# A change to a kernel

A Trainium2 kernel in raw Bass. Each change is traced through the code before it is run; then its result is given, and at the end why.

## The inputs

The reference program's inputs, by name, type and shape:

~~~text
x: float32 [16, 128, 256]
ctx_1024: float32 [16, 128, 256]
mask_1x1xSxS2_ik0: int32 [1, 1, 128, 128]
mask_BxS2_bk0: bool [16, 128]
L0_xattn_wq_w: float32 [256, 256]
L0_xattn_wq_b: float32 [256]
L0_xattn_wk_w: float32 [256, 256]
L0_xattn_wk_b: float32 [256]
L0_xattn_wv_w: float32 [256, 256]
L0_xattn_wv_b: float32 [256]
L0_xattn_out_w: float32 [256, 256]
L0_xattn_out_b: float32 [256]
L0_ffn_w_gate: float32 [8, 256]
L0_ffn_w1: float32 [8, 256, 128]
L0_ffn_w2: float32 [8, 128, 256]
L0_ffn_w3: float32 [8, 256, 128]
L0_ffn_sw1: float32 [256, 256]
L0_ffn_sw2: float32 [256, 256]
L0_ffn_sw3: float32 [256, 256]
L0_ffn_expert_bias: float32 [8]
L1_ffn_router_kernel_DE: float32 [256, 8]
L1_ffn_kernel_gating_EDF: float32 [8, 256, 512]
L1_ffn_kernel_up_EDF: float32 [8, 256, 512]
L1_ffn_kernel_down_EFD: float32 [8, 512, 256]
L2_xattn_Wq: float32 [256, 256]
L2_xattn_bq: float32 [256]
L2_xattn_Wk: float32 [256, 256]
L2_xattn_bk: float32 [256]
L2_xattn_Wv: float32 [256, 256]
L2_xattn_bv: float32 [256]
L2_xattn_Wo: float32 [256, 256]
L2_xattn_bo: float32 [256]
L2_ffn_kernel: float32 [256, 256]
L2_ffn_bias: float32 [256]
L2_ffn_a: float32 [256, 16]
L2_ffn_b: float32 [16, 256]
L3_xattn_Wk1: float32 [256, 256]
L3_xattn_Wq1: float32 [256, 256]
L3_xattn_Wv1: float32 [256, 256]
L3_xattn_Wk2: float32 [256, 256]
L3_xattn_Wq2: float32 [256, 256]
L3_xattn_Wv2: float32 [256, 256]
L3_xattn_W1: float32 [256, 256]
L3_xattn_b1: float32 [256]
L3_xattn_W2: float32 [256, 256]
L3_xattn_b2: float32 [256]
L3_xattn_gamma: float32 [256]
L3_xattn_beta: float32 [256]
L3_ffn_gate_w: float32 [8, 256]
L3_ffn_w1: float32 [8, 1024, 256]
L3_ffn_w2: float32 [8, 256, 1024]
L3_ffn_w3: float32 [8, 1024, 256]
~~~

## The kernel

This version passes the check below. Parts that the changes do not touch are left out, as marked.

~~~python
from contextlib import ExitStack
import concourse.bass as bass
from concourse import mybir
P = 128
TILES = 16
T = 4
GROUPS = TILES // T
STREAMS = 2
TS = T // STREAMS
FIRST = TILES - T
D = 256
KC = D // P
H = 16
HD = D // H
# ... lines 15 to 21 stand in the diff
HID0 = 128
E0 = 10
PAIR = E0 // 2 - 1
VW = HD + 1
HIDS = {1: 512, 3: 1024}
# ... lines 27 to 33 left out
ALU = mybir.AluOpType
ACT = mybir.ActivationFunctionType
AX = mybir.AxisListType.X
# ... lines 37 to 43 stand in the diff
    def __init__(self):
# ... lines 45 to 51 stand in the diff
                b = ACC[self.acc % len(ACC)]
                self.acc += 1
            else:
                b = RING[self.ring % len(RING)]
                self.ring += 1
            table[key] = (b, self.done[b], per[b])
            per[b] += 1
        plan = {key: (b, base, per[b], k) for key, (b, base, k) in table.items()}
        for b in range(8):
            self.done[b] += turns * per[b]
        return plan
def job(plan, key, turn):
    b, base, per, k = plan[key]
    return b, turn * per + (base + k + 1)
class Waits:
    def __init__(self, engine):
        self.engine = engine
        self.plan = None
    def at_least(self, sem, plan, key, turn, more):
# ... lines 71 to 74 left out
        if self.had.get(b, -1) < base + k + more:
            self.had[b] = base + k + more
            self.engine.wait_ge(sem[b], n + more)
        return b
STEPS = {"phase1": 160, "routed": 1, "layer1": 96, "phase3": 133, "last": 16}
def build(nc, ins, out):
    x_in, ctx_in, mask_qk, mask_bk = ins["x"], ins["ctx"], ins["mask_qk"], ins["mask_bk"]
    bp = BankPlan()
# ... lines 83 to 96 left out
    for i in range(T + 3):
        if i < T:
            ffn_steps.append(("up", i))
        if 2 <= i < T + 2:
            ffn_steps.append(("hT", i - 2))
        if i >= 3:
            ffn_steps.append(("down", i - 3))
    for s, i in ffn_steps:
        k1.append(("acc", "y", i) if s == "down" else (s, i))
    l1_keys = [("xT3", 0), ("xT3", 1), ("lg1",), ("rk",)]
    j1 = bp.phase(k1, 1)
    k1f = []
    for key in k1:
        if key == ("xT1", 0):
            k1f += l1_keys[0:3]
        k1f.append(key)
        if key == ("lg",):
            k1f.append(("rk",))
    jf = bp.phase(k1f, GROUPS - 1)
    jr0 = bp.phase([("cnt",), ("gt",)], 1)
# ... lines 117 to 146 stand in the diff
                  ("xT7",)):
        for u in range(STREAMS):
            k3 += [(n, u) for n in names]
    front3 = [(n, u) for u in range(STREAMS) for n in ("cT", "k2", "v2")]
    j3f = bp.phase(front3, 1)
# ... lines 152 to 160 stand in the diff
            return ctx.enter_context(nc.sbuf_tensor(name, shape, dt))
        sems = {}
        def sem(name):
            if name not in sems:
                sems[name] = ctx.enter_context(nc.semaphore(name))
            return sems[name]
        bank = [ctx.enter_context(nc.psum_tensor(f"bank{b}", [P, 512], F32)) for b in range(8)]
        bank_full = [sem(f"bank_full{b}") for b in range(8)]
        bank_empty = [sem(f"bank_empty{b}") for b in range(8)]
        xs_dram = nc.dram_tensor("expert_rows_in", ((SPARE + 1) * SLOT, D), F32, kind="Internal").ap()
        ys_dram = nc.dram_tensor("expert_rows_out", ((SPARE + 1) * SLOT, D), F32, kind="Internal").ap()
        X = sb("x_stream", [P, TILES * D])
        ident = sb("ident", [P, P])
# ... lines 174 to 198 left out
        BIG = sb("work", [P, 12288])
# ... lines 200 to 215 left out
        xT = sb("norm_cols", [P, KC, T * P])
        AO = sb("att_rows", [P, T, D])
        aT = sb("att_cols", [P, KC, T * P])
        V0 = sb("v_rows", [P, T, H, VW])
        SCORE_BIAS = sb("score_bias", [P, H, P])
        EXTRA = sb("extra", [P, 3072])
# ... lines 222 to 246 left out
        tile_e = sb("tile_expert", [1, MOE_TILES], I32)
# ... lines 248 to 260 left out
        WB = [BIG[:, 6144 * u:6144 * (u + 1)] for u in range(2)]
# ... lines 262 to 264 left out
        S16 = EXTRA[:, 0:1024].rearrange("p (t h k) -> p t h k", t=T, h=H)
        S16b = EXTRA[:, 1024:2048].rearrange("p (t h k) -> p t h k", t=T, h=H)
        O16 = EXTRA[:, 2048:3072].rearrange("p (t n) -> p t n", t=T)
# ... lines 268 to 272 left out
        GT = BIG[:, 3712:4224]
        SGR = BIG[:, 4224:5248].rearrange("p (t k n) -> p t k n", t=T, k=2)
        HR = BIG[:, 5248:6272].rearrange("p (a n) -> p a n", a=2 * T)
# ... lines 276 to 286 stand in the diff
        V4 = BIG[:, 2048:3072].rearrange("p (t n) -> p t n", t=T)
        V3 = BIG[:, 3072:4096].rearrange("p (t n) -> p t n", t=T)
        k4T = BIG[:, 4096:5120].rearrange("p (c n) -> p c n", c=KC)
# ... lines 290 to 296 left out
        YA = [buf[:, 0:2 * T * D].rearrange("p (a n) -> p a n", n=D) for buf in (EXTRA, BIG)]
# ... lines 298 to 303 left out
        def per_tile(ps, n=D):
            return ps[:, 0:TS * n].rearrange("p (t n) -> p t n", t=TS)
        xstream = lambda g, u: X[:, ds((T * g + TS * u) * D, TS * D)]
        KM = EXTRA[:, 2048:2048 + T * P]
        dist_i = AO[:, 2, 0:P].bitcast(I32)
        flat_i = AO[:, 3, 0:2 * TILES].bitcast(I32)
        DIST = AO[:, 0, 0:P]
        NEG = AO[:, 1, 0:P]
        xg = lambda g, t: X[:, ds((T * g + t) * D, D)]
        xgroup = lambda g: X[:, ds(g * T * D, T * D)].rearrange("p (t n) -> p t n", t=T)
# ... lines 314 to 322 left out
                  (row_bias[:, :, :].rearrange("p a n -> p (a n)"), ins["row_bias"].partition_broadcast(P)),
                  (col_bias[:, :, :], ins["col_bias"])]
# ... lines 325 to 331 stand in the diff
            nk = PAIRBLK[k]
            q = NA[:, t, :].rearrange("p (h d) -> p h d", h=H)
# ... lines 334 to 341 left out
        def _(sp):
            def load_x(g, name):
                sp.dma_start(xgroup(g), x_in[ds(g * T, T), :, :].rearrange("t p n -> p t n")).then_inc(sem(name), 16)
# ... lines 345 to 356 left out
            for i in range(zrows.shape[0]):
                sp.dma_start(zrows[i, :, :].rearrange("p (r d) -> p r d", d=D), rep(ZERO[:, :], ZCHUNK)).then_inc(sem("lists_zeroed"), 16)
            def ctx_loads():
                b, n = job(j1, ("cT", 1), 0)
                sp.wait_ge(bank_full[b], n + 1)
                sp.dma_start(CG[:, :, :], ctx_in[T:2 * T, :, :].rearrange("t p n -> p t n")).then_inc(sem("ctx_loaded"), 16)
                with sp.Fori(1, GROUPS - 1) as g:
                    b, n = job(jf, ("cT", 1), g)
                    sp.wait_ge(bank_full[b], n)
                    sp.dma_start(CG[:, :, :], ctx_in[ds((g + 1) * T, T), :, :].rearrange("t p n -> p t n")).then_inc(sem("ctx_loaded"), 16)
                    sp.wait_ge(sem("normed_l1"), 2 * g)
                    sp.dma_start(CG2[:, :, :], ctx_in[ds(g * T, T), :, :].rearrange("t p n -> p t n")).then_inc(sem("ctx2_loaded"), 16)
                    sp.wait_ge(sem("rows_sent"), 16 * 2 * T * g)
                    sp.sem_inc(sem("norm_rows_free"), 1)
# ... lines 371 to 374 left out
                sp.sem_inc(sem("norm_rows_free"), 1)
                for i in range(yrows.shape[0]):
                    sp.dma_start(yrows[i, :, :].rearrange("p (r d) -> p r d", d=D), rep(ZERO[:, :], ZCHUNK)).then_inc(sem("results_zeroed"), 16)
# ... lines 378 to 425 stand in the diff
            experts(1)
            b, n = job(j3f, ("cT", 1), 0)
            sp.wait_ge(bank_full[b], n + 1)
            sp.dma_start(CG[:, :, :], ctx_in[T:2 * T, :, :].rearrange("t p n -> p t n")).then_inc(sem("ctx_loaded"), 16)
            with sp.Fori(0, GROUPS - 2) as i:
                b, n = job(j3, ("cT", 1), i)
                sp.wait_ge(bank_full[b], n + 1)
                sp.dma_start(CG[:, :, :], ctx_in[ds((i + 2) * T, T), :, :].rearrange("t p n -> p t n")).then_inc(sem("ctx_loaded"), 16)
                sp.wait_ge(sem("rows_sent"), 16 * 2 * T * (i + (GROUPS + 1)))
                sp.sem_inc(sem("norm_rows_free"), 1)
            sp.wait_ge(sem("rows_sent"), 16 * 2 * T * (2 * GROUPS - 1))
            sp.sem_inc(sem("norm_rows_free"), 1)
            sp.wait_ge(sem("tiles_planned"), 2)
            experts(3)
            with sp.Fori(0, GROUPS) as g:
                sp.wait_ge(sem("x_final"), PRIMED + g + 1)
                sp.dma_start(out[ds(g * T, T), :, :].rearrange("t p n -> p t n"), xgroup(g)).then_inc(sem("out_stored"), 16)
            sp.wait_ge(sem("out_stored"), 16 * GROUPS)
        @block.tensor
        def _(pe):
            empties = Waits(pe)
            def fill(plan, g, key):
                b = empties.at_least(bank_empty, plan, key, g, 0)
                return bank[b], b
            def ready(plan, g, key):
                empties.at_least(bank_empty, plan, key, g, 1)
            def mm(o, l, r, a=True, z=True):
                return pe.matmul(o, l, r, start=a, stop=z)
            def turn_rows(plan, g, name, rows):
                for c in range(KC):
# ... lines 456 to 458 left out
                    m.then_inc(bank_full[b], 1)
            def cols(plan, g, name, w, src):
                for m in range(KC):
# ... lines 462 to 464 left out
                    last.then_inc(bank_full[b], 1)
            def rows2(plan, g, name, w, src):
                for a in range(2):
# ... lines 468 to 472 left out
                    last.then_inc(bank_full[b], 1)
            def rows1(plan, g, name, w, src):
                for t in range(T):
# ... lines 476 to 478 left out
                    last.then_inc(bank_full[b], 1)
            def logits(plan, g, name, w, src=xT):
# ... lines 481 to 484 left out
                last.then_inc(bank_full[b], 1)
            def list_ranks(plan, g, turn):
# ... lines 487 to 493 left out
                last.then_inc(bank_full[b], 1)
# ... lines 495 to 500 left out
            def phase1(plan, turn, g, prev):
# ... lines 502 to 514 left out
                for a, i in att_order:
                    t, m, u, w = i // 2, i % 2, i % KB, i % SB
                    if a == "s":
                        pe.wait_ge(sem("k_heads"), UNITS * g + (i + 1))
                        for j in range(2):
                            ps, b = fill(plan, turn, ("s", i, j))
                            mm(ps[:, :].rearrange("p (h k) -> p h k", h=4), qT[:, m, t * P:(t + 1) * P],
                               Kb[:, u, 4 * j:4 * j + 4, :]).then_inc(bank_full[b], 1)
                    elif a == "p":
                        pe.wait_ge(sem("probs"), UNITS * g + (i + 1))
                        for j in range(2):
# ... lines 526 to 528 left out
                            last.then_inc(bank_full[b], 1)
                    else:
# ... lines 531 to 537 left out
                        if m == 1:
                            last.then_inc(bank_full[b_o], 1)
# ... lines 540 to 555 left out
                for s, i in ffn_steps:
                    t, p = i, PAIR
                    if s == "up":
# ... lines 559 to 561 left out
                        last.then_inc(bank_full[b], 1)
                    elif s == "hT":
# ... lines 564 to 567 left out
                        last.then_inc(bank_full[b], 1)
                    else:
# ... lines 570 to 574 left out
                        last.then_inc(bank_full[b], 1)
            def routed_start():
                pe.wait_ge(sem("choices_counted"), 1)
                ps, b = fill(jr0, 0, ("cnt",))
                mm(ps[:, 0:E], ones[:, :], SEL[:, 0, :]).then_inc(bank_full[b], 1)
# ... lines 580 to 585 left out
                last.then_inc(bank_full[b], 1)
                ready(jr0, 0, ("gt",))
            def routed(g):
                pe.wait_ge(sem("pairs_built"), g + 1)
                ps, b = fill(jr, g, ("ow",))
                for t in range(T):
                    last = pe.transpose(ps[:, t * P:(t + 1) * P], OWS[:, t, :], ident[:, :])
                last.then_inc(bank_full[b], 1)
                ready(jr, g, ("ow",))
                for t in range(T):
                    ps, b = fill(jr, g, ("gu", t))
                    mm(ps[:, :], OWT[:, t, :], GT).then_inc(bank_full[b], 1)
                ps, b = fill(jr, g, ("hs",))
                for t in range(T):
                    ready(jr, g, ("gu", t))
                    for k in range(2):
                        last = mm(ps[:, 0:64], HR[:, 2 * t + k, :], OHS[:, 2 * t + k, :], t == 0 and k == 0, t == T - 1 and k == 1)
                last.then_inc(bank_full[b], 1)
            def routed_end():
                ready(jr, GROUPS - 1, ("hs",))
                ps, b = fill(jr1, 0, ("dn",))
# ... lines 607 to 648 stand in the diff
                    for c in range(KC):
                        for t in range(TS):
                            last = pe.transpose(ps[:, (c * TS + t) * P:(c * TS + t + 1) * P], rows[:, u * TS + t, c * P:(c + 1) * P], ident[:, :])
                    last.then_inc(bank_full[b], 1)
                    ready(plan, turn, (name, u))
                def project(name, u, w, src):
                    ps, b = fill(plan, turn, (name, u))
                    for m in range(KC):
                        for c in range(KC):
                            last = mm(ps[:, m * TS * P:(m + 1) * TS * P], w[:, c, m * P:(m + 1) * P], cols_of(src, u)[:, c, :], c == 0, c == KC - 1)
                    last.then_inc(bank_full[b], 1)
                def project_rows(name, u, w, src):
                    ps, b = fill(plan, turn, (name, u))
                    for t in range(TS):
                        for c in range(KC):
                            last = mm(ps[:, t * D:(t + 1) * D], cols_of(src, u)[:, c, t * P:(t + 1) * P], w[:, c, :], c == 0, c == KC - 1)
                    last.then_inc(bank_full[b], 1)
                def scores(name, u, q, k):
# ... lines 667 to 670 left out
                    last.then_inc(bank_full[b], 1)
                def attend(i, u, pname, oname, v):
# ... lines 673 to 676 left out
                    last.then_inc(bank_full[b], 1)
# ... lines 678 to 681 left out
                    last.then_inc(bank_full[b], 1)
# ... lines 683 to 755 left out
                if following is not None:
# ... lines 757 to 759 left out
            for m in range(KC):
                ps, b = fill(pre, 0, ("wab", m))
                mm(ps[:, 0:D], LORA_A[:, m * P:(m + 1) * P], LORA_B[:, :]).then_inc(bank_full[b], 1)
            pe.wait_ge(sem("w0_loaded"), 16 * len(W0))
            phase1(j1, 0, 0, None)
            with pe.Fori(0, GROUPS - 1) as n:
                phase1(jf, n, n + 1, n)
            routed_start()
            with pe.Fori(0, GROUPS) as g:
                routed(g)
            routed_end()
# ... lines 771 to 779 stand in the diff
            with pe.Fori(0, GROUPS - 1) as g:
                phase3(j3, g, g, g + 1)
            phase3(j3e, 0, GROUPS - 1, None)
            all_experts(3)
        @block.scalar
        def _(act):
            fulls = Waits(act)
            def full(plan, g, key):
                b = fulls.at_least(bank_full, plan, key, g, 1)
                return bank[b], b
            def copy_cols(plan, g, name, dst, bias=None):
                for m in range(KC):
                    ps, b = full(plan, g, (name, m))
                    if bias is None:
                        act.activation(dst[:, m, :], ps[:, :], ACT.Copy).then_inc(bank_empty[b], 1)
                    else:
                        act.activation(dst[:, m, :], ps[:, :], ACT.Identity, bias=col_bias[:, bias, m:m + 1]).then_inc(bank_empty[b], 1)
            def phase1(plan, turn, g, prev):
# ... lines 798 to 803 left out
                for n in range(UNITS + 2):
# ... lines 805 to 810 left out
                    if n >= 2:
                        i = n - 2
                        for j in range(2):
                            ps, b = full(plan, turn, ("p", i, j))
                            act.activation(PT[:, i % KB, 4 * j:4 * j + 4, :], ps[:, :].rearrange("p (h k) -> p h k", h=4), ACT.Copy).then_inc(bank_empty[b], 1)
# ... lines 816 to 824 left out
                for i in range(T + 2):
                    if i < T:
                        t, p = i, PAIR
                        ps, b = full(plan, turn, ("up", i))
# ... lines 829 to 831 left out
                    if i >= 2:
                        ps, b = full(plan, turn, ("hT", i - 2))
                        act.activation(HT0[:, (i - 2) % 3, :], ps[:, 0:256], ACT.Copy).then_inc(bank_empty[b], 1)
            def routed(g):
                ps, b = full(jr, g, ("ow",))
                act.activation(OWT, ps[:, :].rearrange("p (t n) -> p t n", t=T), ACT.Copy).then_inc(bank_empty[b], 1)
# ... lines 838 to 840 left out
            def exps16(g):
                act.wait_ge(sem("shifted16"), g + 1)
                act.activation(EXTRA[:, 1024:2048], EXTRA[:, 1024:2048], ACT.Exp).then_inc(sem("probs16"), 1)
            def router_exps(turn):
                act.wait_ge(sem("router_in"), 2 * turn + 1)
# ... lines 846 to 862 stand in the diff
                    act.activation(dst, per_chunk(ps), ACT.Copy).then_inc(bank_empty[b], 1)
                def biased(name, u, dst, bias):
# ... lines 865 to 871 left out
                def turned_probs(name):
                    for u in streams:
                        ps, b = full(plan, turn, (name, u))
                        act.activation(tiles(PT2, u), per_tile(ps, P), ACT.Copy).then_inc(bank_empty[b], 1)
# ... lines 876 to 898 left out
                for u in streams:
                    ps, b = full(plan, turn, ("v3", u))
                    act.activation(tiles(V3, u), per_tile(ps), ACT.Copy).then_inc(bank_empty[b], 1)
# ... lines 902 to 909 left out
                for u in streams:
                    copy("nT", u, cols_of(xT, u))
                if following is not None:
                    front()
                for u in streams:
                    copy("xT7", u, cols_of(xT, u))
# ... lines 916 to 918 left out
            with act.Fori(0, GROUPS - 1) as n:
                phase1(jf, n, n + 1, n)
            with act.Fori(0, GROUPS) as g:
                routed(g)
            exps16(GROUPS - 1)
# ... lines 924 to 932 stand in the diff
                phase3(j3, g, g, g + 1)
            phase3(j3e, 0, GROUPS - 1, None)
            all_experts(3)
        @block.vector
        def _(dve):
# ... lines 938 to 945 left out
            def alone():
                dve.sem_inc(sem("dve_passed"), 1)
            def enter(turn, per):
                turn_of[0], step[1], step[2] = turn, per, 0
            def leave(turns):
# ... lines 951 to 954 left out
            def full(plan, g, key):
                b = fulls.at_least(bank_full, plan, key, g, 1)
                return bank[b], b
            def evacuated(plan, g, key):
                empties.at_least(bank_empty, plan, key, g, 1)
            def tt(o, a, b, op):
                return dve.tensor_tensor(o, a, b, op)
# ... lines 962 to 1001 left out
            def phase1(plan, turn, g, prev):
# ... lines 1003 to 1030 left out
                def norm_out(t):
# ... lines 1032 to 1036 left out
                    tt(AO[:, t, :].rearrange("p (h d) -> p h d", h=H), o[:, :, 0:HD], bc(r, HD), ALU.mult).then_inc(bank_empty[b], 1)
# ... lines 1038 to 1094 left out
                for i in range(T):
                    ps, b = full(plan, turn, ("up", i))
                    dve.wait_ge(sem("silu_rows"), T * g + (i + 1))
                    pair = ps[:, :].rearrange("p (a n) -> p a n", a=2)
# ... lines 1099 to 1106 left out
            def routed_start():
# ... lines 1108 to 1121 left out
                count, begin, end = small[:, 1, 0:E], small[:, 2, 0:E], small[:, 3, 0:E]
                before = cmpa[:, 0:E * E].rearrange("p (i j) -> p i j", i=E)
# ... lines 1124 to 1138 left out
            def routed(g):
# ... lines 1140 to 1143 left out
                tt(OWS.rearrange("p t (k n) -> p (t k) n", k=2), OHS, bc(WV[:, ds(g * 2 * T, 2 * T)], E * E), ALU.mult).then_inc(sem("pairs_built"), 1)
# ... lines 1145 to 1157 left out
            def layer1_scores(g, between=None):
                dve.wait_ge(sem("norm_rows_free"), g + PRIMED)
# ... lines 1160 to 1180 left out
            def both(g, product, total, first, between):
                for i in range(2):
# ... lines 1183 to 1190 left out
                    dve.wait_ge(sem("products"), 4 * g + (first + i + 1))
# ... lines 1192 to 1264 left out
            def plan_tiles():
# ... lines 1266 to 1298 left out
                d(dve.tensor_copy(tile_e[0:1, :], wide[0:1, 3, 0:J]))
                settle()
# ... lines 1301 to 1329 stand in the diff
                settle()
                for t in range(T):
                    d(dve.scalar_tensor_tensor(xg(g, t), YA[u][:, 2 * t, :], CWP[:, 2 * t:2 * t + 1], xg(g, t), ALU.mult, ALU.add))
                settle()
            def phase3(plan, turn, g, following, front_only=False):
# ... lines 1335 to 1393 left out
                dve.wait_ge(sem("norm_rows_free"), g + (PRIMED + GROUPS))
# ... lines 1395 to 1534 left out
            with dve.Fori(0, GROUPS // 2) as i:
                enter(i, STEPS["last"])
                for u in range(2):
                    g = 2 * i + u
                    dve.wait_ge(sem("x_final"), g + PRIMED)
# ... lines 1540 to 1545 left out
                    last.then_inc(sem("x_final"), 1)
            leave(GROUPS // 2)
        @block.gpsimd
        def _(pool):
            def alone():
                pool.sem_inc(sem("pool_passed"), 1)
# ... lines 1552 to 1577 left out
            def gather(g, turn, u=0):
                pool.tensor_copy(IDXP[:, u, :], IDX[:, ds(g * 2 * T, 2 * T)]).then_inc(sem("gather_index"), 1)
# ... lines 1580 to 1585 left out
            def phase1(plan, turn, g, prev):
# ... lines 1587 to 1592 left out
                def spread(i):
# ... lines 1594 to 1597 left out
                    if i >= KB:
                        b, n = job(plan, ("s", i - KB, 1), turn)
                        pool.wait_ge(bank_full[b], n + 1)
# ... lines 1601 to 1639 left out
            def phase3(plan, turn, g, following, front_only=False):
# ... lines 1641 to 1665 left out
                if following is not None:
# ... lines 1667 to 1674 left out
                pool.wait_ge(c, cn[0])
            for b in range(8):
                pool.sem_inc(bank_full[b], 1)
# ... lines 1678 to 1683 stand in the diff
            k(pool.memset(ones[:, :], 1.0))
            k(pool.memset(neg_half[:, :], -0.5))
            k(pool.memset(lower8[:, :, :], 1.0))
# ... lines 1687 to 1695 left out
            k(pool.iota(jrow_i[0:1, :], [[1, MOE_TILES], [0, E]], base=0, channel_multiplier=0))
# ... lines 1697 to 1700 left out
            sel = lambda o, pat, b, cm, fill, op=ALU.is_ge: k(pool.affine_select(out=o, in_=o, pattern=pat, compare_op=op, fill=fill, base=b, channel_multiplier=cm))
# ... lines 1702 to 1712 left out
            pool.affine_select(out=head_of[:, :], in_=head_of[:, :], pattern=[[HD, 8]], compare_op=ALU.is_ge, fill=0.0,
# ... lines 1714 to 1718 left out
            with pool.Fori(0, GROUPS - 1) as n:
                phase1(jf, n, n + 1, n)
            layer1(GROUPS - 1)
# ... lines 1722 to 1735 stand in the diff
                    gather(2 * i + u, 2 * i + (GROUPS + u), u)
_OUT_SHAPE = (TILES, P, D)
def kernel(**inputs):
# ... lines 1739 to 1741 left out
    A = {k: np.asarray(v) for k, v in inputs.items()}
# ... lines 1743 to 1759 left out
    F = "L0_ffn_"
    gate = np.concatenate([A[F + "w1"], A[F + "sw1"].T.reshape(D, 2, HID0).transpose(1, 0, 2)])
    up = np.concatenate([A[F + "w3"], A[F + "sw3"].T.reshape(D, 2, HID0).transpose(1, 0, 2)])
    down = np.concatenate([A[F + "w2"], A[F + "sw2"].T.reshape(2, HID0, D)])
# ... lines 1764 to 1766 left out
    def experts(gate, up, down):
        hid = gate.shape[2]
        gu = np.concatenate([gate, up], axis=2).reshape(E, KC, P, 2 * hid).transpose(0, 2, 1, 3).reshape(E, P, -1)
        dn = down.reshape(E, hid // P, P, D).transpose(0, 2, 1, 3).reshape(E, P, -1)
        return np.concatenate([gu, dn], axis=2)
# ... lines 1772 to 1781 left out
~~~

## The check

Each version is built for the chip and then run in the instruction-level simulator with its race detector on. The run must end, and the outputs must be finite and agree with the reference within bounds. A version can fail by a data race, a semaphore race, a deadlock, NaN or inf, wrong values, a read of memory that it has not written, or a refusal by the build. The simulator fills memory that was never written with NaN and refuses most reads of bytes that still belong to an earlier tile. The race detector takes semaphore waits and drains, with what follows from them, as order. Queue order serves between TensorE's matmuls and transposes, except in the row-tile case below; on another engine it does not order a compute instruction's write after an earlier compute instruction's read, whatever the distance. It also counts as data races, when nothing orders them, two engines on one PSUM bank and 32-partition quadrant, reads included; two matmuls from different row tiles of one tiling mode into one bank and quadrant; and two Pool instructions in which different Q7 cores both read or both write the same 16 partitions, the cores being counted from each operand's start partition. A wait on an engine's compute instruction covers its earlier compute instructions. Most reads of SBUF or PSUM bytes last written under another tensor's name are refused, padding included.

## Change 1, to the kernel above

~~~diff
--- before.py
+++ after.py
@@ -15,7 +15,7 @@
 E = 8
 NTOK = TILES * P
 CAP = NTOK
-SLOT = 256
+SLOT = 128
 REGION = CAP // SLOT
 MOE_TILES = 2 * NTOK // SLOT + E - 1
 SPARE = E * REGION
@@ -37,7 +37,7 @@
 RMAX = bass.bass_isa.ReduceOp.max
 ds = bass.ds
 PRIMED = 2
-PRIMED_SEMS = ["norm_rows_free", "result_free0", "result_free1", "x_final"]
+PRIMED_SEMS = ["norm_rows_free", "x_final"]
 RING = [0, 1, 2, 3, 4, 5]
 ACC = [6, 7]
 class BankPlan:
@@ -45,7 +45,9 @@
         self.done = [0] * 8
         self.ring = 0
         self.acc = 0
-    def phase(self, keys, turns):
+    def phase(self, keys, turns, ring=None):
+        if ring is not None:
+            self.ring, self.acc = ring, 0
         per, table = [0] * 8, {}
         for key in keys:
             if key[0] == "acc":
@@ -117,30 +119,41 @@
     jr = bp.phase([("ow",)] + [("gu", t) for t in range(T)] + [("hs",)], GROUPS)
     jr1 = bp.phase([("dn",)], 1)
     j2 = bp.phase(l1_keys, 1)
-    def moe_steps(hc, second):
-        seq = [(u, c) for u in range(2 if second else 1) for c in range(hc)]
-        steps = [("xsT", 0)]
-        for i in range(len(seq) + 2):
-            if i < len(seq):
-                steps.append(("up",) + seq[i])
-                if seq[i][0] == 0 and seq[i][1] == hc - 3 and second:
+    def moe_steps(h, kind):
+        ups = [(0, c) for c in range(h)] + [(1, c) for c in range(h)]
+        downs = [(1, c) for c in range(h)] + [(0, c) for c in range(h)]
+        steps = []
+        for n in range(2 * h):
+            if kind != "end":
+                if n == h - 1:
                     steps.append(("xsT", 1))
-            if i >= 2:
-                steps.append(("down",) + seq[i - 2])
+                if n == 2 * h - 1:
+                    steps.append(("xsT", 0))
+            if kind != "end" or ups[n][0] == 0:
+                steps.append(("up",) + ups[n])
+            if kind != "start" or downs[n][0] == 0:
+                steps.append(("down",) + downs[n])
         return steps
     def moe_keys(steps):
         keys = []
         for s in steps:
             if s[0] == "down":
                 if s[2] == 0:
-                    keys += [("acc", "y", s[1], 0), ("acc", "y", s[1], 1)]
+                    keys.append(("acc", "y", s[1]))
             else:
                 keys.append(s)
         return keys
+    LOOPS = MOE_TILES // 2
+    def moe_plan(hid):
+        h = hid // P // 2
+        kinds = (("start", 1), ("loop", LOOPS - 1), ("end", 1))
+        plans = {"first": ([], bp.phase([("xsT", 0)], 1))}
+        for kind, turns in kinds:
+            steps = moe_steps(h, kind)
+            plans[kind] = (steps, bp.phase(moe_keys(steps), turns, 0))
+        return plans
     moe = {}
-    LOOPS = MOE_TILES // 2
-    moe[1] = [(moe_steps(4, True), bp.phase(moe_keys(moe_steps(4, True)), LOOPS)),
-              (moe_steps(4, False), bp.phase(moe_keys(moe_steps(4, False)), 1))]
+    moe[1] = moe_plan(HIDS[1])
     k3 = []
     for names in (("xT4", "q2"), ("s2",), ("k4", "v4"), ("p2", "o2"), ("oT2", "x2"), ("xT5", "f2"),
                   ("xT6", "q3", "k3"), ("s3",), ("v3",), ("p3", "o3"), ("aT", "q4"), ("s4",), ("p4", "o4"), ("nT", "h"), ("ff",),
@@ -152,9 +165,7 @@
     at = k3.index(("xT7", 0))
     j3 = bp.phase(k3[:at] + front3 + k3[at:] + [("lg1",), ("rk",)], GROUPS - 1)
     j3e = bp.phase(k3 + [("lg1",), ("rk",)], 1)
-    moe[3] = [(moe_steps(8, True), bp.phase(moe_keys(moe_steps(8, True)), LOOPS)),
-              (moe_steps(8, False), bp.phase(moe_keys(moe_steps(8, False)), 1))]
-    tiles_before = {1: (0, 0), 3: (LOOPS + 1, LOOPS)}
+    moe[3] = moe_plan(HIDS[3])
     ctx = ExitStack()
     with ctx:
         def sb(name, shape, dt=F32):
@@ -276,11 +287,11 @@
         HS = BIG[:, 6272:6336]
         EO = BIG[:, 6336:6592]
         wide = SCORE_BIAS[0:1, :, :].rearrange("p h k -> p (h k)")[:, 0:6 * MOE_TILES * E].rearrange("p (a n) -> p a n", a=6)
-        XS = aT[:, :, :].rearrange("p c (h n) -> p c h n", h=2)
-        xsT = xT[:, :, :].rearrange("p c (u n) -> p u c n", u=2)
+        XS = aT[:, 0, :].rearrange("p (u n) -> p u n", u=2)
+        xsT = xT[:, :, :].rearrange("p c (u n) -> p u c n", u=4)
         SG = SCORE_BIAS[:, 0:12, :].rearrange("p (b a) k -> p b (a k)", b=len(RING))
-        HT = EXTRA[:, 0:2048].rearrange("p (c n) -> p c n", c=8)
-        YS = AO[:, :, :].rearrange("p (u h) n -> p u h n", u=2)
+        HT = EXTRA[:, 0:2048].rearrange("p (u c n) -> p u c n", u=2, c=8)
+        YS = AO[:, 0:2, :]
         SC2 = BIG[:, 0:512].rearrange("p (t k) -> p t k", t=T)
         PT2 = BIG[:, 512:1024].rearrange("p (t k) -> p t k", t=T)
         V2 = BIG[:, 1024:2048].rearrange("p (t n) -> p t n", t=T)
@@ -325,7 +336,7 @@
         w1loads = [(W0["q"], ins["w0q"]), (W0["k"], ins["w0k"]), (W0["v"], ins["w0v"]), (W0["o"], ins["w0o"]),
                    (W13, ins["w13"]), (W2, ins["w2"])]
         w3loads = [(W3[n], ins["w3" + n]) for n in L3N] + [(KER, ins["kernel"])]
-        ZCHUNK = 10
+        ZCHUNK = 43
         zrows = xs_dram.rearrange("(a p r) d -> a p (r d)", p=P, r=ZCHUNK)
         yrows = ys_dram.rearrange("(a p r) d -> a p (r d)", p=P, r=ZCHUNK)
         def score_products(tt, dst, t, k):
@@ -378,48 +389,66 @@
             def experts(layer):
                 wsrc = ins[f"moe{layer}"]
                 width = wsrc.shape[2]
-                def load_weights(u, j):
+                h = HIDS[layer] // P // 2
+                split = KC * 4 * h * P
+                def load_up(u, j):
                     e = sp.value_load(tile_e[0:1, ds(j, 1)], min_val=0, max_val=E - 1)
-                    sp.dma_start(WB[u][:, 0:width], wsrc[ds(e, 1), :, :].rearrange("a p n -> p (a n)")).then_inc(sem(f"w_loaded{u}"), 16)
+                    sp.dma_start(WB[u][:, 0:split], wsrc[ds(e, 1), :, 0:split].rearrange("a p n -> p (a n)")).then_inc(sem(f"up_loaded{u}"), 16)
+                def load_down(u, j):
+                    e = sp.value_load(tile_e[0:1, ds(j, 1)], min_val=0, max_val=E - 1)
+                    sp.dma_start(WB[u][:, split:width], wsrc[ds(e, 1), :, split:width].rearrange("a p n -> p (a n)")).then_inc(sem(f"down_loaded{u}"), 16)
                 def load_rows(u, j):
                     r = sp.value_load(tile_r[0:1, ds(j, 1)], min_val=0, max_val=SPARE)
-                    sp.dma_start(XS[:, u, :, :], xs_dram[ds(r * SLOT, SLOT), :].rearrange("(h p) d -> p h d", p=P)).then_inc(sem(f"rows_loaded{u}"), 16)
-                def load(u, j):
-                    load_rows(u, j)
-                    load_weights(u, j)
-                def buffers_free(plan, turn, u):
-                    b, n = job(plan, ("acc", "y", u, 1), turn)
+                    sp.dma_start(XS[:, u, :], xs_dram[ds(r * SLOT, SLOT), :]).then_inc(sem(f"rows_loaded{u}"), 16)
+                def filled(plan, turn, key):
+                    b, n = job(plan, key, turn)
                     sp.wait_ge(bank_full[b], n + 1)
-                def store(plan, turn, pair, u, j):
-                    for h in range(2):
-                        b, n = job(plan, ("acc", "y", u, h), turn)
-                        sp.wait_ge(bank_empty[b], n + 1)
+                    sp.sem_inc(sem("sp_passed"), 1)
+                def store(plan, turn, u, j):
+                    b, n = job(plan, ("acc", "y", u), turn)
+                    sp.wait_ge(bank_empty[b], n + 1)
+                    sp.sem_inc(sem("sp_passed"), 1)
                     r = sp.value_load(tile_r[0:1, ds(j, 1)], min_val=0, max_val=SPARE)
-                    sp.dma_start(ys_dram[ds(r * SLOT, SLOT), :].rearrange("(h p) d -> p h d", p=P), YS[:, u, :, :]).then_inc(sem(f"y_stored{u}"), 16)
-                    sp.wait_ge(sem(f"y_stored{u}"), (pair + tiles_before[layer][u] + 1) * 16)
-                    sp.sem_inc(sem(f"result_free{u}"), 1)
-                loop, tail = moe[layer][0][1], moe[layer][1][1]
-                load_weights(0, 0)
+                    sp.dma_start(ys_dram[ds(r * SLOT, SLOT), :], YS[:, u, :]).then_inc(sem(f"y_stored{u}"), 16)
+                first, start, loop, end = (moe[layer][kind][1] for kind in ("first", "start", "loop", "end"))
+                def pair(plan, turn, i, before, more):
+                    filled(plan, turn, ("xsT", 1))
+                    if more:
+                        load_rows(1, 2 * i + 3)
+                    filled(plan, turn, ("up", 0, h - 1))
+                    load_up(0, 2 * i + 2)
+                    if before:
+                        filled(plan, turn, ("acc", "y", 1))
+                        load_down(1, 2 * i + 1)
+                        store(plan, turn, 1, 2 * i - 1)
+                    if more:
+                        filled(plan, turn, ("xsT", 0))
+                        load_rows(0, 2 * i + 4)
+                        filled(plan, turn, ("up", 1, h - 1))
+                        load_up(1, 2 * i + 3)
+                    filled(plan, turn, ("acc", "y", 0))
+                    load_down(0, 2 * i + 2)
+                    store(plan, turn, 0, 2 * i)
+                load_up(0, 0)
+                load_down(0, 0)
                 sp.wait_ge(sem("rows_sent"), 16 * 2 * TILES * (1 if layer == 1 else 2))
                 load_rows(0, 0)
                 load_rows(1, 1)
-                load_weights(1, 1)
+                load_up(1, 1)
+                load_down(1, 1)
+                filled(first, 0, ("xsT", 0))
+                load_rows(0, 2)
                 if layer == 1:
                     sp.sem_inc(sem("norm_rows_free"), 1)
                     for dst, src in w3loads:
                         sp.dma_start(dst, src).then_inc(sem("w3_loaded"), 16)
                     sp.dma_start(CG[:, :, :], ctx_in[0:T, :, :].rearrange("t p n -> p t n")).then_inc(sem("ctx_loaded"), 16)
-                with sp.Fori(0, LOOPS - 1) as i:
-                    for u in range(2):
-                        buffers_free(loop, i, u)
-                        load(u, 2 * i + (2 + u))
-                        store(loop, i, i, u, 2 * i + u)
-                i = LOOPS - 1
-                buffers_free(loop, i, 0)
-                load(0, 2 * LOOPS)
-                for u in range(2):
-                    store(loop, i, i, u, 2 * i + u)
-                store(tail, 0, LOOPS, 0, 2 * LOOPS)
+                pair(start, 0, 0, False, True)
+                with sp.Fori(0, LOOPS - 2) as n:
+                    pair(loop, n, n + 1, True, True)
+                pair(loop, LOOPS - 2, LOOPS - 1, True, False)
+                store(end, 0, 1, 2 * LOOPS - 1)
+                store(end, 0, 0, 2 * LOOPS)
             ctx_loads()
             sp.wait_ge(sem("tiles_planned"), 1)
             sp.wait_ge(sem("results_zeroed"), 16 * yrows.shape[0])
@@ -607,42 +636,55 @@
                 for e in range(E):
                     last = mm(ps[0:E, 0:D], HS[:, E * e:E * e + E], W2[:, e, :], e == 0, e == E - 1)
                 last.then_inc(bank_full[b], 1)
-            def experts(layer, turn, pair, steps, plan):
+            def experts(layer, i, kind, turn, before, before_turn):
+                steps, plan = moe[layer][kind]
                 hc = HIDS[layer] // P
-                before = [pair + n for n in tiles_before[layer]]
-                ybank = {}
+                earlier = [0, 0] if layer == 1 else [LOOPS + 1, LOOPS]
                 up = {u: WB[u][:, 0:KC * 2 * hc * P].rearrange("p (c n) -> p c n", c=KC) for u in range(2)}
                 dn = {u: WB[u][:, KC * 2 * hc * P:KC * 2 * hc * P + hc * D].rearrange("p (c n) -> p c n", c=hc) for u in range(2)}
+                def emptied_before(key):
+                    b, n = job(before, key, before_turn)
+                    pe.wait_ge(bank_empty[b], n + 1)
+                ybank = {}
                 for s in steps:
                     u = s[1]
                     if s[0] == "xsT":
-                        pe.wait_ge(sem(f"rows_loaded{u}"), 16 * (before[u] + 1))
-                        ps, b = fill(plan, turn, s)
-                        for c in range(KC):
-                            for h in range(2):
-                                last = pe.transpose(ps[:, (2 * c + h) * P:(2 * c + h + 1) * P], XS[:, u, h, c * P:(c + 1) * P], ident[:, :])
-                        last.then_inc(bank_full[b], 1)
+                        pe.wait_ge(sem(f"rows_loaded{u}"), 16 * (i + (earlier[u] + (2 if u == 0 else 1))))
+                        turned_rows(plan, turn, u)
                     elif s[0] == "up":
-                        c = s[2]
-                        if c == 0:
-                            pe.wait_ge(sem(f"w_loaded{u}"), 16 * (before[u] + 1))
-                            ready(plan, turn, ("xsT", u))
+                        if s[2] == 0:
+                            pe.wait_ge(sem(f"up_loaded{u}"), 16 * (i + (earlier[u] + 1)))
+                            if u == 0:
+                                emptied_before(("xsT", 0))
+                            else:
+                                ready(plan, turn, ("xsT", 1))
                         ps, b = fill(plan, turn, s)
                         for a in range(2):
-                            for k in range(KC):
-                                last = mm(ps[:, a * 256:(a + 1) * 256], up[u][:, k, (a * hc + c) * P:(a * hc + c + 1) * P],
-                                          xsT[:, u, k, :], k == 0, k == KC - 1)
+                            for j in range(2):
+                                c = 2 * s[2] + j
+                                for k in range(KC):
+                                    last = mm(ps[:, (2 * a + j) * P:(2 * a + j + 1) * P], up[u][:, k, (a * hc + c) * P:(a * hc + c + 1) * P],
+                                              xsT[:, u, k, :], k == 0, k == KC - 1)
                         last.then_inc(bank_full[b], 1)
                     else:
-                        c = s[2]
-                        if c == 0:
-                            ybank[u] = [fill(plan, turn, ("acc", "y", u, h)) for h in range(2)]
-                        ready(plan, turn, ("up", u, c))
-                        for h in range(2):
-                            ps, b = ybank[u][h]
-                            last = mm(ps[:, 0:D], HT[:, c, h * P:(h + 1) * P], dn[u][:, c, :], c == 0, c == hc - 1)
-                            if c == hc - 1:
-                                last.then_inc(bank_full[b], 1)
+                        if s[2] == 0:
+                            pe.wait_ge(sem(f"down_loaded{u}"), 16 * (i + (earlier[u] + (1 if u == 0 else 0))))
+                            ybank[u] = fill(plan, turn, ("acc", "y", u))
+                        if u == 0:
+                            ready(plan, turn, ("up", 0, s[2]))
+                        else:
+                            emptied_before(("up", 1, s[2]))
+                        ps, b = ybank[u]
+                        for j in range(2):
+                            c = 2 * s[2] + j
+                            last = mm(ps[:, 0:D], HT[:, u, c, :], dn[u][:, c, :], c == 0, c == hc - 1)
+                        if c == hc - 1:
+                            last.then_inc(bank_full[b], 1)
+            def turned_rows(plan, turn, u):
+                ps, b = fill(plan, turn, ("xsT", u))
+                for c in range(KC):
+                    last = pe.transpose(ps[:, c * P:(c + 1) * P], XS[:, u, c * P:(c + 1) * P], ident[:, :])
+                last.then_inc(bank_full[b], 1)
             def phase3(plan, turn, g, following, front_only=False):
                 def turned(name, u, rows):
                     ps, b = fill(plan, turn, (name, u))
@@ -771,9 +813,13 @@
             layer1_logits(j2, 0, GROUPS - 1)
             list_ranks(j2, 0, GROUPS - 1)
             def all_experts(layer):
-                with pe.Fori(0, LOOPS) as i:
-                    experts(layer, i, i, *moe[layer][0])
-                experts(layer, 0, LOOPS, *moe[layer][1])
+                first, start, loop = (moe[layer][kind][1] for kind in ("first", "start", "loop"))
+                pe.wait_ge(sem("rows_loaded0"), 16 * (1 if layer == 1 else LOOPS + 2))
+                turned_rows(first, 0, 0)
+                experts(layer, 0, "start", 0, first, 0)
+                with pe.Fori(0, LOOPS - 1) as n:
+                    experts(layer, n + 1, "loop", n, loop, n - 1)
+                experts(layer, LOOPS, "end", 0, loop, LOOPS - 2)
             all_experts(1)
             pe.wait_ge(sem("w3_loaded"), 16 * len(w3loads))
             phase3(j3f, 0, 0, None, True)
@@ -846,17 +892,19 @@
                 act.activation(small[:, 1, :], small[:, 1, :], ACT.Exp).then_inc(sem("router_exp"), 1)
                 act.wait_ge(sem("router_in"), 2 * turn + 2)
                 act.activation(small[:, 8, 0:T], small[:, 8, 0:T], ACT.Exp).then_inc(sem("router_exp"), 1)
-            def experts(layer, turn, pair, steps, plan):
-                hc = HIDS[layer] // P
+            def experts(layer, i, kind, turn):
+                steps, plan = moe[layer][kind]
+                h = HIDS[layer] // P // 2
                 for s in steps:
                     if s[0] == "up":
                         ps, b = full(plan, turn, s)
                         act.activation(SG[:, b, :], ps[:, 0:256], ACT.Silu).then_inc(sem("silu_slots"), 1)
-                    elif s[0] == "down" and s[2] == hc - 1:
+                    elif s[0] == "down" and s[2] == h - 1:
                         u = s[1]
-                        ps, b = full(plan, turn, ("acc", "y", u, 0))
-                        act.wait_ge(sem(f"result_free{u}"), pair + (PRIMED + tiles_before[layer][u]))
-                        act.activation(YS[:, u, 0, :], ps[:, 0:D], ACT.Copy).then_inc(bank_empty[b], 1)
+                        ps, b = full(plan, turn, ("acc", "y", u))
+                        stored = i - u + (0 if layer == 1 else LOOPS + 1 - u)
+                        act.wait_ge(sem(f"y_stored{u}"), 16 * (stored + PRIMED))
+                        act.activation(YS[:, u, :], ps[:, 0:D], ACT.Copy).then_inc(bank_empty[b], 1)
             def phase3(plan, turn, g, following, front_only=False):
                 def copy(name, u, dst):
                     ps, b = full(plan, turn, (name, u))
@@ -924,9 +972,10 @@
             copy_cols(j2, 0, "xT3", kT)
             router_exps(GROUPS - 1)
             def all_experts(layer):
-                with act.Fori(0, LOOPS) as i:
-                    experts(layer, i, i, *moe[layer][0])
-                experts(layer, 0, LOOPS, *moe[layer][1])
+                experts(layer, 0, "start", 0)
+                with act.Fori(0, LOOPS - 1) as n:
+                    experts(layer, n + 1, "loop", n)
+                experts(layer, LOOPS, "end", 0)
             all_experts(1)
             phase3(j3f, 0, 0, None, True)
             with act.Fori(0, GROUPS - 1) as g:
@@ -1301,29 +1350,30 @@
                 dve.tensor_copy(tile_r[0:1, :], wide[0:1, 5, 0:J]).then_inc(sem("tiles_planned"), 1)
                 d(dve.memset(base[:, :], 0.0))
                 settle()
-            def experts(layer, turn, pair, steps, plan):
-                hc = HIDS[layer] // P
-                first = 0 if layer == 1 else MOE_TILES * (HIDS[1] // P)
+            def experts(layer, i, kind, turn):
+                steps, plan = moe[layer][kind]
+                h = HIDS[layer] // P // 2
+                first = 0 if layer == 1 else MOE_TILES * (HIDS[1] // P // 2)
                 n = 0
                 for s in steps:
                     if s[0] == "xsT":
-                        ps, b = full(plan, turn, s)
-                        dve.tensor_copy(xsT[:, s[1], :, :], ps[:, :].rearrange("p (c n) -> p c n", c=KC)).then_inc(bank_empty[b], 1)
+                        rows_out(plan, turn, s[1])
                     elif s[0] == "up":
                         _, u, c = s
                         n += 1
                         ps, b = full(plan, turn, s)
-                        dve.wait_ge(sem("silu_slots"), pair * (2 * hc) + (first + n))
-                        tt(HT[:, c, :], ps[:, 256:512], SG[:, b, :], ALU.mult).then_inc(bank_empty[b], 1)
-                    elif s[2] == hc - 1:
-                        u = s[1]
-                        ps, b = full(plan, turn, ("acc", "y", u, 1))
-                        dve.wait_ge(sem(f"result_free{u}"), pair + (PRIMED + tiles_before[layer][u]))
-                        dve.tensor_copy(YS[:, u, 1, :], ps[:, 0:D]).then_inc(bank_empty[b], 1)
+                        dve.wait_ge(sem("silu_slots"), i * (2 * h) + (first + n))
+                        tt(HT[:, u, 2 * c:2 * c + 2, :], ps[:, 256:512].rearrange("p (c n) -> p c n", c=2),
+                           SG[:, b, :].rearrange("p (c n) -> p c n", c=2), ALU.mult).then_inc(bank_empty[b], 1)
+            def rows_out(plan, turn, u):
+                ps, b = full(plan, turn, ("xsT", u))
+                dve.tensor_copy(xsT[:, u, :, :], ps[:, 0:D].rearrange("p (c n) -> p c n", c=KC)).then_inc(bank_empty[b], 1)
             def all_experts(layer):
-                with dve.Fori(0, LOOPS) as i:
-                    experts(layer, i, i, *moe[layer][0])
-                experts(layer, 0, LOOPS, *moe[layer][1])
+                rows_out(moe[layer]["first"][1], 0, 0)
+                experts(layer, 0, "start", 0)
+                with dve.Fori(0, LOOPS - 1) as n:
+                    experts(layer, n + 1, "loop", n)
+                experts(layer, LOOPS, "end", 0)
             def combine(g, turn, u=0):
                 d(dve.tensor_copy(CWP[:, :], CW[:, ds(g * 2 * T, 2 * T)]))
                 dve.wait_ge(sem(f"rows_gathered{u}"), 16 * 2 * T * (turn + 1))
@@ -1678,6 +1728,8 @@
                 pool.sem_inc(bank_empty[b], 1)
             for n in PRIMED_SEMS:
                 pool.sem_inc(sem(n), PRIMED)
+            for u in range(2):
+                pool.sem_inc(sem(f"y_stored{u}"), 16 * PRIMED)
             pool.memset(ZERO[:, :], 0.0).then_inc(sem("zero_set"), 1)
             k(pool.memset(ident[:, :], 0.0))
             k(pool.memset(tri[:, :], 1.0))
@@ -1722,14 +1774,14 @@
             pool.wait_ge(sem("absmax"), 1)
             pool.partition_all_reduce(MX[:, 2:3], MX[:, 1:2], P, RMAX).then_inc(sem("absmax_all"), 1)
             for u in range(2):
-                pool.wait_ge(sem(f"y_stored{u}"), 16 * (LOOPS + 1 - u))
+                pool.wait_ge(sem(f"y_stored{u}"), 16 * (PRIMED + LOOPS + 1 - u))
             gather(0, 0)
             phase3(j3f, 0, 0, None, True)
             with pool.Fori(0, GROUPS - 1) as g:
                 phase3(j3, g, g, g + 1)
             phase3(j3e, 0, GROUPS - 1, None)
             for u in range(2):
-                pool.wait_ge(sem(f"y_stored{u}"), 32 * (LOOPS + 1 - u))
+                pool.wait_ge(sem(f"y_stored{u}"), 16 * (PRIMED + 2 * (LOOPS + 1 - u)))
             with pool.Fori(0, GROUPS // 2) as i:
                 for u in range(2):
                     pool.wait_ge(sem("x_final"), 2 * i + (PRIMED + u - 1))
~~~

### Trace

1. The diff, in order.
- `SLOT = 128`: REGION 2048/128 = 16, MOE_TILES 32+7 = 39, SPARE 128; both DRAM lists have 129*128 = 16512 rows.
- `PRIMED_SEMS` loses `result_free0/1`; `y_stored0/1` is primed by Pool with 32.
- `BankPlan.phase` gains `ring`; `moe_steps` is rewritten, `moe_keys` changed and `moe_plan` new (first/start/loop/end).
- Views XS, xsT, HT, YS change; ZCHUNK is 43.
- SP `experts`: split `up_loaded`/`down_loaded`, new `pair`, and `store` without a `y_stored` wait.
- PE, ACT and DVE `experts` are rewritten, with `turned_rows` and `rows_out`.
- Pool waits on `y_stored` are shifted by PRIMED.

2. Shapes. 16512/(128*43) = 3, so the zeroing views divide exactly. `wide` takes 6*39*8 = 1872 of the 2048 columns of SCORE_BIAS. XS is aT[:,0,:], 512 columns as 2 x 256. xsT has u=4, n=128. HT is 2*8*128 = 2048 columns of EXTRA. YS is two 256-column rows. `split` for layer 1 is 2*4*2*128 = 2048 and PE's `up` view is 2*2*4*128 = 2048; for layer 3 both are 4096. The growth of `tile_e` and `tile_r` is 64 bytes each, that of `jrow_i` and `jrow` 512 bytes each. The planner's body is left out. All printed shapes agree.

3. Bank plan. With h=2, the loop's ring keys are up00, xsT1, up01, up10, xsT0, up11 on banks 0 to 5, and acc y1 on 6, y0 on 7. The start has the same ring keys and y0 on 6. With h=4 there are ten ring keys: up00 0, up01 1, up02 2, xsT1 3, up03 4, up10 5, up11 0, up12 1, xsT0 2, up13 3, in both start and loop. Does `job(loop, key, n - 1)` at n=0 name the start's fill? For up11 in bank 0, per=2, k=1: base-2+2 = base, and the start's own count is (base-2)+1+1 = base. They are equal. The end uses turn LOOPS-2 = 17, the last of 18 turns. This closes.

4. Load counts, LOOPS=19. Rows0: tiles 0 and 2, then 2i+4 for i=0..17, giving 20. Rows1: 1+18 = 19. Up0 and down0: 1+19 = 20. Up1: 1+18; down1: 1+18. PE's xsT0 in trip i waits for i+2 loads: 2 at the first trip, 11 at trip 9, 20 at trip 18. Down1 in trip i waits for i loads: 1 at trip 1, 19 at the end. Layer 3 offsets are [20, 19]. Each buffer has one load in flight, since the next is issued after a `filled` on the matmul that consumed the last. No early count.

5. Is any weight or row buffer overwritten while read? `load_up(0, ...)` follows `("up", 0, h - 1)`, `load_down(1, ...)` follows acc y1, and `load_rows(1, ...)` follows xsT1. Each waits on PE's last reader. Closed.

6. HT and xsT. DVE writes HT[0] after bank_full of up(0,c), which PE issues after the last trip's down(0). HT[1] is written from up(1,0) on, after down(1,h-1). down(1,c) waits for the earlier trip's up(1,c) to be emptied. xsT[0] is rewritten after the xsT0 transpose, behind up(0,·). The transposes and matmuls complete in program order by the Trainium skill's TensorE page. DVE counts `silu_slots` as i*2h + first + n; layer 1 yields 39*2 = 78 = `first` of layer 3. Closed.

7. PSUM. ACT reads columns 0:256 of an up bank, and DVE then waits on `silu_slots` before it reads the bank, so they do not overlap. Four groups in an up bank run one after another, so a later `start` clears no open group. An acc bank has one reader, ACT.

8. Deadlock? PE's trip needs loads that SP issues after earlier fills; SP's store needs only ACT's copy; ACT's copy needs the store of one trip earlier for the same u. No cycle appears.

9. YS reuse. ACT waits for `16 * (stored + PRIMED)`: u=0 at trip i needs i stores; u=1 needs i-1. At trip 0, 32 is met by Pool. The Trainium skill's DMA page says a DMA's semaphore must be 0 at first use, and this one is at 32; whether the check enforces that is not shown. Pool's increment precedes the first store through ACT's wait, so the waits are ordered.

10. The removed wait. The old `store` ended with `sp.wait_ge(sem(f"y_stored{u}"), ...)`, so every store to `ys_dram` had landed before the next was issued. The new one ends at the `dma_start`. Are two stores of different u ever to the same rows? The destination is `ys_dram[ds(r * SLOT, SLOT), :]` with r up to SPARE, and the list has exactly one slot past the regions. 39 tiles is the worst case for 4096 assignments over eight experts; ordinary counts fill about 36, and the names and bounds indicate that surplus tiles take r = SPARE = 128. The lines that compute the values of r are left out.

11. Take tiles 36, 37, 38 as surplus. SP issues `store(loop, 17, 0, 36)`, then for 37 waits on bank_empty of the end's acc y1. ACT's copy for it waits `y_stored1 >= 16*(18+2)`, which covers stores 1 to 35 of u=1, not store 36. PE's waits are on weight loads and banks. So nothing waits on `y_stored0` for store 36 before store 37 starts. Store 38 waits, through ACT, on store 36 only, not on 37. Both pairs write rows 16384 to 16511.

12. Does the SP queue order them? The Trainium skill's DMA page says two DMAs on one queue are not ordered in their writes; only the completion semaphore orders. Both write the same zeros, yet the accesses overlap with no order. Layer 3 repeats the pattern.

13. Other users of the removed wait: Pool waits on both final `y_stored` counts before gathering, so reads of `ys_dram` are covered.

14. Forecast: pipeline, counts and banks hold up. The weak place is the surplus tiles' stores to the one spare slot, a DRAM write-write race that is met whenever two neighbouring tiles are surplus. A pass would need the planner to leave fewer than two surplus tiles, or to place them otherwise.

Verdict before the run: it fails with a data race (chance of passing: 32 in 100).

### Result

The version failed with a data race.

~~~text
RaceCondition: Single-core race (core 0)
WRITE(expert_rows_out) without proper synchronization with prior op WRITE(expert_rows_out) that updates y_stored0 to 336, but this WRITE only waited on y_stored0 >= 320. Both are SDMA packets (numbered per (queue, engine) ring, over the whole run, in the order their producers registered them): prior is packets on HWDGE queue of SP (qSPDynamicHW) engines 0,1,2,3,4,5,6,7,8,9,10,11,12,13,14,15 (#201 on engine 0); current is packets on HWDGE queue of SP (qSPDynamicHW) engines 0,1,2,3,4,5,6,7,8,9,10,11,12,13,14,15 (#202 on engine 0): same ring (engine 0), but no packet from #201 up to (not includin [cut]
Prior Instruction I-640 :  SP DMACopy out=[dt.float32@expert_rows_out_set:R[SP_tmp_638][[256, 128], [1, 256]], R64[SP_bcreg1_lo:SP_bcreg1_hi]] in=[dt.float32@att_rows_set:[[1024, 128], [1, 256]], R64[SP_bcreg1_lo:SP_bcreg1_hi]] queue=qSPDynamicHW mode=Copy oob_is_err=True cce_op=AluOpType.bypass single_packet=False ant_dge_precooked=True  update:S[y_stored0]+=16
Current Instruction I-658 :  SP DMACopy out=[dt.float32@expert_rows_out_set:R[SP_tmp_656][[256, 128], [1, 256]], R64[SP_bcreg1_lo:SP_bcreg1_hi]] in=[dt.float32@att_rows_set+256:[[1024, 128], [1, 256]], R64[SP_bcreg1_lo:SP_bcreg1_hi]] queue=qSPDynamicHW mode=Copy oob_is_err=True cce_op=AluOpType.bypass single_packet=False ant_dge_precooked=True  update:S[y_stored1]+=16
~~~

## Trying a fix

Steps 10 to 12 found it: the prior write, y_stored0 to 336 = 16 * (PRIMED + 19), is tile 36's store; I-658, updating y_stored1, is tile 37's, covered only to y_stored0 >= 320. Each store needs the other buffer's previous store landed before issue; waiting there keeps computation overlapped.

~~~diff
--- before.py
+++ after.py
@@ -405,7 +405,10 @@
                     sp.wait_ge(bank_full[b], n + 1)
                     sp.sem_inc(sem("sp_passed"), 1)
-                def store(plan, turn, u, j):
+                stored_before = (0, 0) if layer == 1 else (LOOPS + 1, LOOPS)
+                def store(plan, turn, u, j, others):
                     b, n = job(plan, ("acc", "y", u), turn)
                     sp.wait_ge(bank_empty[b], n + 1)
+                    sp.sem_inc(sem("sp_passed"), 1)
+                    sp.wait_ge(sem(f"y_stored{1 - u}"), 16 * (others + (PRIMED + stored_before[1 - u])))
                     sp.sem_inc(sem("sp_passed"), 1)
                     r = sp.value_load(tile_r[0:1, ds(j, 1)], min_val=0, max_val=SPARE)
@@ -421,5 +424,5 @@
                         filled(plan, turn, ("acc", "y", 1))
                         load_down(1, 2 * i + 1)
-                        store(plan, turn, 1, 2 * i - 1)
+                        store(plan, turn, 1, 2 * i - 1, i)
                     if more:
                         filled(plan, turn, ("xsT", 0))
@@ -429,5 +432,5 @@
                     filled(plan, turn, ("acc", "y", 0))
                     load_down(0, 2 * i + 2)
-                    store(plan, turn, 0, 2 * i)
+                    store(plan, turn, 0, 2 * i, i)
                 load_up(0, 0)
                 load_down(0, 0)
@@ -448,6 +451,6 @@
                     pair(loop, n, n + 1, True, True)
                 pair(loop, LOOPS - 2, LOOPS - 1, True, False)
-                store(end, 0, 1, 2 * LOOPS - 1)
-                store(end, 0, 0, 2 * LOOPS)
+                store(end, 0, 1, 2 * LOOPS - 1, LOOPS)
+                store(end, 0, 0, 2 * LOOPS, LOOPS)
             ctx_loads()
             sp.wait_ge(sem("tiles_planned"), 1)
~~~

Before tile 2i is stored, i stores of buffer 1 have landed; before tile 2i - 1, i stores of buffer 0. That chains all stores, the end's and layer 3's included, with offsets 20 and 19 there. Each awaited store was issued earlier by SP, so no new deadlock cycle arises, and the next increment of the awaited count follows the wait. The remaining risk is a second fault in the unrun layer 3 part, such as a reuse of shared buffers. Chance of passing: 77 in 100.

The patched version passed the check.

The run confirms the order of the stores in both layers, though the patched version was not run on a chip. It cures the fault. The cause's "Each store needs" is too wide: only stores to the same rows need the order, and their rows are known at run time. Given up is the overlap of neighbouring stores; separate spare rows per buffer would be another place, but the values of `tile_r` are computed in left-out lines.

## Why change 1 failed

The rule is from the Trainium skill's DMA page: one queue does not order two DMAs' writes, and only the completion semaphore does. Before the change, the `y_stored` wait that ended `store` made each store to `ys_dram` land before SP issued the next.

On a chip the order is equally missing, but surplus tiles probably write equal zeros that no gather uses. The left-out lines decide that, so harm is open; not run.

The trace in hindsight. Steps 10 to 12 decided it, and they hold but for the points on left-out lines named next.

Step 10's "ordinary counts fill about 36" and the spare slot for surplus tiles were a guess over left-out lines; the reported overlap makes the shared slot likely. Step 12's "Both write the same zeros" also rests on such lines and stays open.

Step 9's doubt about `y_stored` standing at 32 before its first DMA is settled for the check, since the patched version keeps that priming and passes; for a chip it is not run. The closures of steps 2 to 7 concern lines which the patched version keeps. Step 8's "SP's store needs only ACT's copy" holds for the failing version; the patch adds a wait on the other buffer's store there, and the run still ends.

To carry over. When a change removes a completion wait after a DMA store, check whether a later DMA can touch the same bytes before that store has landed, surplus tiles sent to a spare slot included, and whether another wait still orders the two. A wait on the same buffer's earlier store does not by itself order the other buffer's.
